# A change to a kernel

A Trainium2 kernel in Tile for eight cores. Each change is traced through the code before it is run; then its result is given, and at the end why.

## The inputs

From the reference program:

~~~python
kernel_name = 'mk_vit_tower_d1_tok_img256_r4_34f72c'
~~~

The reference program's inputs, by name, type and shape, before any split over the cores:

~~~text
x: bfloat16 [16, 1, 128, 512]
L0_tok_W: bfloat16 [64, 64]
L0_tok_b: bfloat16 [64]
L0_tok_pos_embed: bfloat16 [1, 1024, 64]
L0_attn_Wk: bfloat16 [64, 64]
L0_attn_bk: bfloat16 [64]
L0_attn_Wq: bfloat16 [64, 64]
L0_attn_bq: bfloat16 [64]
L0_attn_Wv: bfloat16 [64, 64]
L0_attn_bv: bfloat16 [64]
L0_attn_Wr: bfloat16 [64, 64]
L0_attn_br: bfloat16 [64]
L0_ffn_gate_w: bfloat16 [64, 16]
L0_ffn_gate_b: bfloat16 [16]
L0_ffn_w1: bfloat16 [16, 64, 128]
L0_ffn_w2: bfloat16 [16, 64, 128]
L0_ffn_w3: bfloat16 [16, 128, 64]
~~~

## The kernel

This version passes the check below.

~~~python
from concourse import mybir, bass
from concourse.libnrt import PhysicalAddress
from concourse.replica_groups import get_dma_mask_from_physical, logical_to_physical_core_id
BF = mybir.dt.bfloat16
F32 = mybir.dt.float32
ALU = mybir.AluOpType
ACT = mybir.ActivationFunctionType
AX = mybir.AxisListType
EPS = 1e-5
def input_shard_spec():
    return {"x": (("core_a", "core_b", "hbm"), None, None, None)}
def kernel(tc, ins, outs):
    nc = tc.nc
    out = outs[0]
    from contextlib import ExitStack
    with ExitStack() as st:
        cp = st.enter_context(tc.tile_pool(name="const", bufs=1))
        wp = st.enter_context(tc.tile_pool(name="work", bufs=1))
        rp = st.enter_context(tc.tile_pool(name="rot", bufs=3))
        hp = st.enter_context(tc.tile_pool(name="hps", bufs=1, space=bass.MemoryType.PSUM))
        ps = st.enter_context(tc.tile_pool(name="ps", bufs=6, space=bass.MemoryType.PSUM))
        ET = mybir.EngineType
        st.enter_context(tc.manual_schedule(engines={ET.PE, ET.DVE, ET.Activation, ET.Pool}))
        def bank(dt=F32):
            return ps.tile([128, 512 if dt == F32 else 1024], dt, tag="b", name="b")
        X = cp.tile([128, 8, 128], BF, name="X")
        xs = ins["x"].rearrange("i o (m r) (q f) -> (i o m) q r f", r=8, q=4)
        wst = cp.tile([64, 5, 64], BF, name="wst")
        bqr = cp.tile([1, 64], BF, name="bqr")
        bqb = cp.tile([128, 1], BF, name="bqb")
        bvc = cp.tile([65, 1], BF, name="bvc")
        wrb = cp.tile([65, 64], BF, name="wrb")
        pos = cp.tile([65, 1024], BF, name="pos")
        gw = cp.tile([128, 16], BF, name="gw")
        gb = cp.tile([1, 16], BF, name="gb")
        w1 = cp.tile([128, 16, 128], BF, name="w1")
        w2 = cp.tile([128, 16, 128], BF, name="w2")
        w3 = cp.tile([128, 16, 64], BF, name="w3")
        for q, eng in enumerate((nc.gpsimd, nc.sync, nc.scalar, nc.sync)):
            eng.dma_start(out=X[q:128:4, :, :], in_=xs[:, q, :, :])
        nc.scalar.dma_start(out=wst[:, 0, :], in_=ins["L0_tok_W"][:, :])
        nc.scalar.dma_start(out=pos[0:64, :], in_=ins["L0_tok_pos_embed"].rearrange("o (c j) e -> (o c) (j e)", j=16))
        nc.scalar.preload_act_table_set("natural_log_exp_and_others")
        nc.sync.dma_start(out=pos[64:65, :].rearrange("o (j e) -> o j e", e=64),
                          in_=ins["L0_tok_b"][None, None, :].to_broadcast([1, 16, 64]))
        nc.sync.dma_start(out=wst[:, 1, :], in_=ins["L0_attn_Wk"][:, :])
        nc.sync.dma_start(out=wst[:, 2, :], in_=ins["L0_attn_Wq"][:, :])
        nc.sync.dma_start(out=wst[:, 3, :], in_=ins["L0_attn_Wv"][:, :])
        nc.sync.dma_start(out=wst[:, 4, :], in_=ins["L0_attn_Wr"][:, :])
        nc.sync.dma_start(out=bqr[:], in_=ins["L0_attn_bq"][None, :])
        nc.sync.dma_start(out=bqb[0:64, :], in_=ins["L0_attn_bq"][:, None])
        nc.sync.dma_start(out=bqb[64:128, :], in_=ins["L0_attn_bq"][:, None])
        nc.sync.dma_start(out=bvc[0:64, :], in_=ins["L0_attn_bv"][:, None])
        nc.sync.dma_start(out=wrb[64:65, :], in_=ins["L0_attn_br"][None, :])
        nc.sync.dma_start(out=gb[:], in_=ins["L0_ffn_gate_b"][None, :])
        nc.sync.dma_start(out=gw[0:64, :], in_=ins["L0_ffn_gate_w"][:, :])
        nc.sync.dma_start(out=gw[64:128, :], in_=ins["L0_ffn_gate_w"][:, :])
        for t, n in ((w1, "L0_ffn_w1"), (w2, "L0_ffn_w2")):
            sw = ins[n].rearrange("e d h -> d e h")
            nc.sync.dma_start(out=t[0:64], in_=sw)
            nc.sync.dma_start(out=t[64:128], in_=sw)
        nc.sync.dma_start(out=w3[:], in_=ins["L0_ffn_w3"].rearrange("e h o -> h e o"))
        ones = cp.tile([128, 128], BF, name="ones")
        nc.vector.memset(ones[:], 1.0)
        idf = cp.tile([128, 128], F32, name="idf")
        nc.vector.memset(idf[:], 1.0)
        epst = cp.tile([128, 1], F32, name="epst")
        nc.vector.memset(epst[:], EPS)
        nc.vector.memset(bvc[64:65, :], 1.0)
        mask = cp.tile([128, 16, 8], BF, name="mask")
        nc.vector.memset(mask[:], 1.0)
        sel = cp.tile([128, 8, 128], BF, name="sel")
        nc.vector.memset(sel[:], 1.0)
        id2 = cp.tile([65, 2, 64], BF, name="id2")
        nc.vector.memset(id2[64:65], 1.0)
        bd = cp.tile([128, 4, 128], BF, name="bd")
        nc.vector.memset(bd[:], 0.0)
        selT = cp.tile([128, 1152], BF, name="selT")
        nc.vector.memset(selT[:], 0.0)
        gwf = cp.tile([128, 2, 16], F32, name="gwf")
        nc.vector.memset(gwf[:], 0.0)
        M = cp.tile([128, 128], BF, name="M")
        nc.vector.memset(M[:], 0.0)
        idh = cp.tile([128, 128], BF, name="idh")
        every = [cp.tile([128, 8, 512], BF, name=f"every{i}") for i in range(2)]
        nc.gpsimd.affine_select(out=idf[:], in_=idf[:], compare_op=ALU.is_equal, fill=0.0, base=0,
                                pattern=[[-1, 128]], channel_multiplier=1)
        idb = cp.tile([128, 128], BF, name="idb")
        nc.vector.tensor_copy(idb[:], idf[:])
        nc.vector.tensor_scalar(idh[:], idf[:], 0.5, None, op0=ALU.mult)
        nc.vector.tensor_copy(id2[0:64], idb[0:64, 0:64][:, None, :].to_broadcast([64, 2, 64]))
        wst2 = cp.tile([64, 5, 2, 64], BF, name="wst2")
        nc.gpsimd.affine_select(out=mask[:], in_=mask[:], compare_op=ALU.is_ge, fill=0.0, base=0,
                                pattern=[[-8, 16], [0, 8]], channel_multiplier=1)
        nc.gpsimd.affine_select(out=mask[:], in_=mask[:], compare_op=ALU.is_ge, fill=0.0, base=7,
                                pattern=[[8, 16], [0, 8]], channel_multiplier=-1)
        nc.gpsimd.affine_select(out=sel[:], in_=sel[:], compare_op=ALU.is_ge, fill=0.0, base=7,
                                pattern=[[-128, 8], [-1, 128]], channel_multiplier=8)
        nc.gpsimd.affine_select(out=sel[:], in_=sel[:], compare_op=ALU.is_ge, fill=0.0, base=0,
                                pattern=[[128, 8], [1, 128]], channel_multiplier=-8)
        nc.gpsimd.tensor_copy(selT[:].rearrange("p (c x) -> p c x", x=144)[:, :, 0:16],
                              mask[:, :, 0][:, None, :].to_broadcast([128, 8, 16]))
        nc.gpsimd.tensor_copy(wst2[:, 1:5], wst[:, 1:5, None, :].to_broadcast([64, 4, 2, 64]))
        bqc = cp.tile([128, 1], F32, name="bqc")
        wrT = cp.tile([128, 64], BF, name="wrT")
        nc.vector.tensor_copy(wst2[:, 0:1], wst[:, 0:1, None, :].to_broadcast([64, 1, 2, 64]))
        maskf = mask[:].rearrange("p a b -> p (a b)")
        def warm(n):
            t = bank()
            for _ in range(n):
                nc.tensor.matmul(t[:], ones[:], ones[:][:, None, :].to_broadcast([128, 4, 128]), start=True, stop=True)
        def prep(lo, hi):
            wps = bank(BF)
            for i in range(lo, hi):
                nc.tensor.transpose(wps[:, i * 64:(i + 1) * 64],
                                    wst2[:, i, :, :].rearrange("p a b -> p (a b)"), idb[0:64, 0:64])
            wv = wps[:, 0:320].rearrange("p (i o) -> p i o", o=64)
            m = min(hi, 4)
            eng = nc.vector.tensor_copy if lo == 0 else nc.scalar.copy
            eng(bd[0:64, lo:m, 0:64], wv[0:64, lo:m, :])
            eng(bd[64:128, lo:m, 64:128], wv[64:128, lo:m, :])
            return wv
        warm(9)
        XT = wp.tile([128, 8, 128], BF, name="XT")
        Xr = wp.tile([128, 16, 8, 8], BF, name="Xr")
        xv = X[:].rearrange("p r (j c) -> p j r c", c=8)
        for i in range(2):
            nc.vector.tensor_copy(Xr[:, 8 * i:8 * i + 8], xv[:, 8 * i:8 * i + 8])
        prep(0, 1)
        h = [bank() for i in range(2)]
        xps = [bank(BF) for i in range(2)]
        for j2 in range(8):
            nc.tensor.transpose(xps[j2 // 4][:, (j2 % 4) * 128:(j2 % 4 + 1) * 128],
                                Xr[:, 2 * j2:2 * j2 + 2].rearrange("p j r c -> p (j r c)"), idb[:])
        for i in range(2):
            nc.vector.tensor_copy(XT[:, 4 * i:4 * i + 4, :].rearrange("p a b -> p (a b)"), xps[i][:, 0:512])
        for i in range(2):
            for j2 in range(4):
                nc.tensor.matmul(h[i][:, j2 * 128:(j2 + 1) * 128], XT[:, 4 * i + j2, :], bd[:, 0, :],
                                 start=(j2 == 0), stop=False, skip_group_check=True)
            nc.tensor.matmul(h[i][:], id2[:].rearrange("p a b -> p (a b)"), pos[:, i * 512:(i + 1) * 512],
                             start=False, stop=True, skip_group_check=True)
        class Norm:
            def load(self, src):
                self.src = src
                self.hc = rp.tile([128, 8, 64], F32, name="hc")
                nc.scalar.copy(self.hc[:], src)
            def squares(self):
                self.sq = rp.tile([128, 8, 64], F32, name="sq")
                nc.scalar.activation(self.sq[:], self.src, ACT.Square)
            def sums(self):
                self.s = rp.tile([128, 8], F32, name="s")
                nc.vector.tensor_reduce(self.s[:], self.hc[:], AX.X, ALU.add)
            def mean(self):
                self.m = rp.tile([128, 8], F32, name="m")
                nc.vector.tensor_scalar(self.m[:], self.s[:], 1.0 / 64, None, op0=ALU.mult)
                self.m2 = rp.tile([128, 8], F32, name="m2")
                nc.vector.scalar_tensor_tensor(self.m2[:], self.s[:], 1.0 / 4096, self.s[:], ALU.mult, ALU.mult)
            def center(self, xc):
                self.xc = xc
                nc.gpsimd.tensor_tensor(xc, self.hc[:], self.m[:][:, :, None].to_broadcast([128, 8, 64]), ALU.subtract)
            def square(self):
                self.ss = rp.tile([128, 8], F32, name="ss")
                nc.vector.tensor_reduce(self.ss[:], self.sq[:], AX.X, ALU.add)
            def var(self):
                v = rp.tile([128, 8], F32, name="v")
                nc.vector.scalar_tensor_tensor(v[:], self.ss[:], 1.0 / 64, self.m2[:], ALU.mult, ALU.subtract)
                lnv = rp.tile([128, 8], F32, name="lnv")
                nc.scalar.activation(lnv[:], v[:], ACT.Ln, bias=epst[:])
                self.r = rp.tile([128, 8], F32, name="r")
                nc.scalar.activation(self.r[:], lnv[:], ACT.Exp, scale=-0.5)
            def scale(self, dst, eng=None):
                (eng or nc.vector).tensor_tensor(dst, self.xc, self.r[:][:, :, None].to_broadcast([128, 8, 64]), ALU.mult)
        warm(3)
        xc = wp.tile([128, 16, 64], F32, name="xc")
        xnb = wp.tile([128, 16, 64], BF, name="xnb")
        ln = [Norm(), Norm()]
        for i in range(2):
            ln[i].load(h[i][:].rearrange("p (j e) -> p j e", e=64))
            ln[i].squares()
        h2 = [hp.tile([128, 2, 4, 64], F32, name=f"h2_{i}") for i in range(2)]
        for i in range(2):
            for a in range(2):
                nc.tensor.matmul(h2[i][64 * a:64 * a + 64], id2[:, 0, :],
                                 pos[:, None, (8 * a + 4 * i) * 64:(8 * a + 4 * i + 4) * 64].to_broadcast([65, 2, 256]),
                                 start=True, stop=False, skip_group_check=True)
            for jp in range(2):
                for img in range(2):
                    for a in range(2):
                        nc.tensor.matmul(h2[i][64 * a:64 * a + 64, img, 2 * jp:2 * jp + 2, :],
                                         XT[:, 4 * a + 2 * i + jp, 64 * img:64 * img + 64], bd[:, 0, :],
                                         start=False, stop=False, skip_group_check=True)
        wv = prep(1, 5)
        warm(7)
        ln[0].sums()
        ln[0].mean()
        ln[0].center(xc[:, 0:8, :])
        ln[0].square()
        ln[1].sums()
        ln[0].var()
        ln[1].mean()
        ln[1].center(xc[:, 8:16, :])
        ln[1].square()
        ln[1].var()
        for i in range(2):
            ln[i].scale(xnb[:, 8 * i:8 * i + 8, :])
        nc.scalar.copy(wrT[:], wv[:, 4, :])
        nc.scalar.copy(wrb[0:64, :], wv[0:64, 4, :])
        xnbf = xnb[:].rearrange("p j e -> p (j e)")
        xn = wp.tile([128, 16, 64], F32, name="xn")
        xlo = wp.tile([128, 16, 64], BF, name="xlo")
        for i in range(2):
            hs = slice(8 * i, 8 * i + 8)
            ln[i].scale(xn[:, hs, :], nc.gpsimd)
            nc.gpsimd.tensor_tensor(xlo[:, hs, :], xn[:, hs, :], xnb[:, hs, :], ALU.subtract)
            if i == 0:
                nc.gpsimd.tensor_copy(bqc[:], bqb[:])
        nc.gpsimd.tensor_copy(gwf[0:64, 0, :], gw[0:64, :])
        nc.gpsimd.tensor_copy(gwf[64:128, 1, :], gw[64:128, :])
        for i in range(2):
            nc.gpsimd.memset(every[i][:, 1:8, :].bitcast(F32), 0.0)
        cc = st.enter_context(tc.collective(replica_groups=[list(range(8))], shared_outs=[e[:] for e in every], sems=2))
        nqm = wp.tile([128, 8, 16], BF, name="nqm")
        kmx = wp.tile([128, 2], F32, name="kmx")
        vT = wp.tile([128, 8, 128], BF, name="vT")
        qps, kps, vps = [bank(), bank()], [], []
        for i in range(2):
            nc.tensor.matmul(qps[i][:], ones[0:1, :], bqr[:, None, :].to_broadcast([1, 8, 64]),
                             start=True, stop=False, skip_group_check=True)
        for i in range(2):
            qp = qps[i]
            for c in range(4):
                s0 = (4 * i + c) * 128
                nc.tensor.matmul(qp[:, c * 128:(c + 1) * 128], xnbf[:, s0:s0 + 128], bd[:, 2, :],
                                 start=False, stop=True, skip_group_check=True)
            nc.vector.tensor_reduce(nqm[:, 4 * i:4 * i + 4, :],
                                    qp[:].rearrange("p (c g k) -> p c g k", g=16, k=8), AX.X, ALU.max, negate=True)
            kp = bank()
            nc.tensor.matmul(kp[:], bd[:, 1, :], xnbf[:, i * 512:(i + 1) * 512], start=True, stop=True)
            kps.append(kp)
        def values(i):
            vp = bank()
            for c in range(4):
                s0 = (4 * i + c) * 128
                nc.tensor.matmul(vp[:, c * 128:(c + 1) * 128], xnbf[:, s0:s0 + 128], bd[:, 3, :],
                                 start=(c == 0), stop=True, skip_group_check=True)
            vps.append(vp)
        values(0)
        values(1)
        nqps = bank(BF)
        nc.tensor.transpose(nqps[:, 0:128], nqm[:].rearrange("p c g -> p (c g)"), idb[:])
        nqT = wp.tile([128, 128], BF, name="nqT")
        nc.scalar.copy(nqT[:], nqps[:, 0:128])
        for i in range(2):
            nc.vector.tensor_reduce(kmx[:, i:i + 1], kps[i][:], AX.X, ALU.max)
        nkm = wp.tile([128, 1], F32, name="nkm")
        nc.vector.tensor_reduce(nkm[:], kmx[:], AX.X, ALU.max, negate=True)
        eQ = wp.tile([128, 1024], BF, name="eQ")
        Qn = wp.tile([128, 1024], BF, name="Qn")
        for i in range(2):
            qp = bank()
            nc.tensor.matmul(qp[:], bd[:, 2, :], xnbf[:, i * 512:(i + 1) * 512], start=True, stop=False,
                             skip_group_check=True)
            for c in range(4):
                nc.tensor.matmul(qp[:, c * 128:(c + 1) * 128], sel[:, 4 * i + c, :], nqT[:],
                                 start=False, stop=True, skip_group_check=True)
            nc.scalar.activation(eQ[:, i * 512:(i + 1) * 512], qp[:], ACT.Exp, bias=bqc[:])
        for i in range(2):
            nc.vector.tensor_copy(vT[:, 4 * i:4 * i + 4, :].rearrange("p a b -> p (a b)"), vps[i][:])
        def addT(lhs, rhs, i):
            lv = lhs.rearrange("c (p j) -> c p j", j=16)
            for j4 in range(4):
                for a in range(2):
                    nc.tensor.matmul(h2[i][64 * a:64 * a + 64, :, j4, :], lv[:, :, 8 * a + 4 * i + j4], rhs,
                                     start=False, stop=False, skip_group_check=True)
        def bias(i):
            nc.tensor.matmul(h2[i][:], bvc[:].to_broadcast([65, 128]),
                             wrb[:, None, :].to_broadcast([65, 8, 64]), start=False, stop=False, skip_group_check=True)
        xlof = xlo[:].rearrange("p j e -> p (j e)")
        for i in range(2):
            addT(xnbf, idb[:], i)
        sps = bank()
        for c in range(8):
            nc.tensor.matmul(sps[:, 0:128], selT[:, c * 128:(c + 1) * 128], eQ[:, c * 128:(c + 1) * 128],
                             start=(c == 0), stop=(c == 7))
        eKo = wp.tile([128, 1024], BF, name="eKo")
        eK = wp.tile([128, 8, 128], BF, name="eK")
        ks = wp.tile([128, 2], F32, name="ks")
        kst = wp.tile([128, 1], F32, name="kst")
        rk = wp.tile([128, 1], F32, name="rk")
        ekp = [bank(BF), bank(BF)]
        for i in range(2):
            nc.scalar.activation(eKo[:, i * 512:(i + 1) * 512], kps[i][:], ACT.Exp, bias=nkm[:], accum_out=ks[:, i:i + 1])
        lq = wp.tile([128, 128], F32, name="lq")
        rq = wp.tile([128, 128], BF, name="rq")
        nc.scalar.activation(lq[:], sps[:, 0:128], ACT.Ln)
        nc.scalar.activation(rq[:], lq[:], ACT.Exp, scale=-1.0)
        for i in range(2):
            for c in range(4):
                s0 = (4 * i + c) * 128
                nc.tensor.transpose(ekp[i][:, c * 128:(c + 1) * 128], eKo[:, s0:s0 + 128], idb[:])
            nc.vector.tensor_copy(eK[:, 4 * i:4 * i + 4, :].rearrange("p a b -> p (a b)"), ekp[i][:, 0:512])
            if i == 0:
                bias(0)
                bias(1)
        nc.vector.tensor_tensor(kst[:], ks[:, 0:1], ks[:, 1:2], ALU.add)
        qbs = []
        for i in range(2):
            qb = bank()
            qbs.append(qb)
            for c in range(4):
                nc.tensor.matmul(qb[:, c * 128:(c + 1) * 128], sel[:, 4 * i + c, :], rq[:],
                                 start=(c == 0), stop=True, skip_group_check=True)
        def normQ(i):
            nc.vector.tensor_tensor(Qn[:, i * 512:(i + 1) * 512], eQ[:, i * 512:(i + 1) * 512], qbs[i][:], ALU.mult)
        cps = bank()
        for c in range(8):
            nc.tensor.matmul(cps[:, 0:128], vT[:, c, :], eK[:, c, :], start=(c == 0), stop=(c == 7))
        normQ(0)
        addT(xlof, idb[:], 0)
        cT = wp.tile([128, 128], BF, name="cT")
        nc.vector.tensor_tensor(cT[:], cps[:, 0:128], maskf, ALU.mult)
        nc.vector.reciprocal(rk[:], kst[:])
        normQ(1)
        mps = bank()
        nc.tensor.matmul(mps[:, 0:64], cT[:], wrT[:], start=True, stop=True)
        addT(xlof, idb[:], 1)
        for img in range(2):
            r = slice(64 * img, 64 * img + 64)
            nc.scalar.activation(M[r, r], mps[r, 0:64], ACT.Copy, scale=rk[r])
        gps = bank()
        nc.tensor.matmul(gps[:, 0:16], ones[0:64, :], gw[0:64, :], start=True, stop=True, skip_group_check=True)
        nc.tensor.matmul(gps[:, 16:32], ones[0:1, :], gb[:], start=False, stop=True, skip_group_check=True)
        Gb = cp.tile([128, 2, 1, 16], F32, name="Gb")
        nc.vector.tensor_copy(Gb[:].rearrange("p a o e -> p (a o e)"), gps[:, 0:32])
        for i in range(2):
            addT(Qn[:], M[:], i)
        h = h2
        o = [every[i][:, 0, :] for i in range(2)]
        ov = out.rearrange("(r m) (c a i j) e -> a i m c r (j e)", m=2, a=2, i=2, j=4)
        def core0(arm):
            phys = logical_to_physical_core_id(arm.logical - arm.logical % 8, arm.node_id_4)
            return PhysicalAddress.from_phys(phys, node_id=arm.node_id_4)
        def finished(i):
            nc.scalar.copy(o[i], hv2[i].rearrange("p j e -> p (j e)"))
        def gather(i):
            if i:
                for a in range(2):
                    nc.sync.dma_start(out=ov[a, i, :, :, 0].rearrange("m c x -> c m x"),
                                      in_=o[i][64 * a:64 * a + 64].rearrange("c (m x) -> c m x", m=2))
            for arm in tc.SwitchCoreId([ET.Pool], n=512):
                rank, to = arm.logical % 8, core0(arm)
                if rank:
                    cc.remote_dma(every[i][:, rank, :], o[i], remote_sem=cc.sems[i], pid=to.pnc, routing_id=to.rid,
                                  dma_engine_mask=get_dma_mask_from_physical(arm.pa.phys, to.phys))
                else:
                    cc.wait_entry_barrier(synchronizes=[every[i][:]])
                    inc = 0
                    for r in range(1, 8):
                        phys = logical_to_physical_core_id(arm.logical + r, arm.node_id_4)
                        inc += bin(get_dma_mask_from_physical(phys, to.phys)).count("1")
                    cc.wait_inc(cc.sems[i], inc, acquire=[every[i][:]])
            for a in range(2):
                for m in range(2):
                    eng = nc.scalar if i and m else nc.sync
                    eng.dma_start(out=ov[a, i, m, :, i:8], in_=every[i][64 * a:64 * a + 64, i:8, m * 256:(m + 1) * 256])
        dp = st.enter_context(tc.tile_pool(name="dram", bufs=1, space=bass.MemoryType.DRAM))
        NPE = 6
        xTf, xTb, dbc, x2, gates, lps = [], [], [], [], [], []
        for i in range(2):
            xTf.append(wp.tile([128, 512], F32, name=f"xTf{i}"))
            xTb.append(wp.tile([128, 512], BF, name=f"xTb{i}"))
            dbc.append(wp.tile([128, 16, 512], BF, name=f"dbc{i}"))
            x2.append(wp.tile([128, 8, 64], BF, name=f"x2_{i}"))
            gates.append(wp.tile([128, 8, 16], BF, name=f"gates{i}"))
        ths, ges, Ls, mG, pbs = {}, {}, {}, {}, {}
        def raw(i):
            tp = bank()
            hf = n2[i].hc[:].rearrange("p j e -> p (j e)")
            for j2 in range(4):
                nc.tensor.transpose(tp[:, j2 * 128:(j2 + 1) * 128], hf[:, j2 * 128:(j2 + 1) * 128], idf[:])
            nc.scalar.copy(xTf[i][:], tp[:])
        def turn(i):
            tp = bank(BF)
            x2f = x2[i][:].rearrange("p j e -> p (j e)")
            for j2 in range(4):
                nc.tensor.transpose(tp[:, j2 * 128:(j2 + 1) * 128], x2f[:, j2 * 128:(j2 + 1) * 128], idb[:])
            return lambda: nc.scalar.copy(xTb[i][:], tp[:, 0:512])
        def logits(i):
            lps.append(bank())
            for j2 in range(4):
                nc.tensor.matmul(lps[i][:, j2 * 32:(j2 + 1) * 32], xTf[i][:, j2 * 128:(j2 + 1) * 128],
                                 gwf[:].rearrange("p a b -> p (a b)"), start=(j2 == 0), stop=True, skip_group_check=True)
        def offset(i):
            mG[i] = rp.tile([128, 8, 16], F32, name="mG")
            nc.gpsimd.tensor_tensor(mG[i][:], n2[i].m[:][:, :, None].to_broadcast([128, 8, 16]),
                                    Gb[:, 0].to_broadcast([128, 8, 16]), ALU.mult)
        def normed(i, part):
            if part == 0:
                Ls[i] = rp.tile([128, 8, 16], F32, name="Ls")
                nc.vector.tensor_tensor(Ls[i][:], lps[i][:, 0:128].rearrange("p (j e) -> p j e", e=16), mG[i][:],
                                        ALU.subtract)
            elif part == 1:
                nc.vector.tensor_tensor(Ls[i][:], Ls[i][:], n2[i].r[:][:, :, None].to_broadcast([128, 8, 16]), ALU.mult)
            else:
                nc.vector.tensor_tensor(Ls[i][:], Ls[i][:], Gb[:, 1].to_broadcast([128, 8, 16]), ALU.add)
        mxs, tss = {}, {}
        def top(i):
            mxs[i] = mx = rp.tile([128, 8, 8], F32, name="mx")
            for j in range(8):
                nc.vector.max(mx[:, j, :], Ls[i][:, j, :])
        def gating_a(i, fill=()):
            fill = list(fill) + [lambda: None] * 3
            Lv, mx = Ls[i][:], mxs[i]
            sm = rp.tile([128, 8], F32, name="sm")
            nc.vector.tensor_tensor(sm[:], mx[:, :, 0], mx[:, :, 1], ALU.add)
            fill[0]()
            tss[i] = t = rp.tile([128, 8, 16], F32, name="t")
            nc.vector.scalar_tensor_tensor(t[:], sm[:][:, :, None].to_broadcast([128, 8, 16]), -0.5, Lv,
                                           ALU.mult, ALU.add)
            fill[1]()
        def chosen(i):
            ges[i] = ge = rp.tile([128, 8, 16], F32, name="ge")
            nc.vector.tensor_tensor(ge[:], Ls[i][:], mxs[i][:, :, 1:2].to_broadcast([128, 8, 16]), ALU.is_ge)
        def tanh(i):
            ths[i] = th = rp.tile([128, 8, 16], F32, name="th")
            nc.scalar.activation(th[:], tss[i][:], ACT.Tanh)
        def gating_b(i):
            nc.vector.scalar_tensor_tensor(gates[i][:], ths[i][:], 1.0, ges[i][:], ALU.add, ALU.mult)
        def gating_c(i):
            dps = bank()
            nc.tensor.matmul(dps[:, 0:128], gates[i][:].rearrange("p j e -> p (j e)"), idh[:], start=True, stop=True)
            dT = rp.tile([128, 128], BF, name="dT")
            nc.vector.tensor_copy(dT[:], dps[:, 0:128])
            dd = dp.tile([2, 16, 4, 128], BF, name=f"dd{i}")
            nc.sync.dma_start(out=dd[:].rearrange("b e a c -> a b e c"), in_=dT[:])
            for lo, hi in ((0, 4), (4, 8), (8, 16)) if i else ((NPE, 8), (8, 12), (12, 16)):
                for par in range(2):
                    src = dd[par, lo:hi].rearrange("e a c -> (e a c)")[None, :].to_broadcast([64, (hi - lo) * 512])
                    nc.sync.dma_start(out=dbc[i][64 * par:64 * par + 64, lo:hi, :].rearrange("p e f -> p (e f)"), in_=src)
        def spread(i, e):
            pb = bank()
            for j in range(8):
                par = j % 2
                nc.tensor.matmul(pb[64 * par:64 * par + 64, (j // 2) * 128:(j // 2 + 1) * 128],
                                 gates[i][:, j, e:e + 1].to_broadcast([128, 64]), idh[:],
                                 start=True, stop=True, skip_group_check=True)
            if e < 2:
                pbs[e] = pb
            else:
                nc.scalar.copy(dbc[i][:, e, :], pb[:])
        n2 = [Norm(), Norm()]
        hv2 = [h[i][:].rearrange("p a j e -> p (a j) e") for i in range(2)]
        xc2 = wp.tile([128, 16, 64], F32, name="xc2")
        n2[0].load(hv2[0])
        n2[0].squares()
        raw(0)
        n2[1].load(hv2[1])
        n2[1].squares()
        warm(2)
        n2[0].sums()
        n2[0].mean()
        n2[0].center(xc2[:, 0:8, :])
        n2[0].square()
        offset(0)
        n2[0].var()
        n2[1].sums()
        n2[1].mean()
        logits(0)
        raw(1)
        n2[0].scale(x2[0][:], nc.gpsimd)
        offset(1)
        n2[1].center(xc2[:, 8:16, :])
        warm(3)
        normed(0, 0)
        n2[1].square()
        normed(0, 1)
        n2[1].var()
        normed(0, 2)
        nc.scalar.preload_act_table_set("silu_and_others")
        logits(1)
        copy0 = turn(0)
        top(0)
        normed(1, 0)
        gating_a(0, [lambda: normed(1, 1)])
        tanh(0)
        chosen(0)
        normed(1, 2)
        copy0()
        gating_b(0)
        n2[1].scale(x2[1][:], nc.gpsimd)
        warm(4)
        steps = [(i, e) for i in range(2) for e in range(16)]
        n = len(steps)
        av, bv, sv, hv = {}, {}, {}, {}
        def first(k):
            i, e = steps[k]
            av[k] = [bank(), bank()]
            for par in range(2):
                r = slice(64 * par, 64 * par + 64)
                nc.tensor.matmul(av[k][par][:], w1[r, e, :], xTb[i][r, :], start=True, stop=True)
        def gated(k):
            i, e = steps[k]
            if k < 2:
                xd = xds[k]
            else:
                xd = rp.tile([128, 512], BF, name="xd", bufs=5)
                nc.gpsimd.tensor_tensor(xd[:], xTb[i][:], dbc[i][:, e, :], ALU.mult)
            bv[k] = [bank(), bank()]
            for par in range(2):
                r = slice(64 * par, 64 * par + 64)
                nc.tensor.matmul(bv[k][par][:], w2[r, e, :], xd[r, :], start=True, stop=True)
        def silu(k):
            sv[k] = []
            for par in range(2):
                s1 = rp.tile([128, 512], BF, name="s1", bufs=6)
                nc.scalar.activation(s1[:], av[k][par][:], ACT.Silu)
                sv[k].append(s1)
        def hidden(k):
            hv[k] = []
            for par in range(2):
                hd = rp.tile([128, 512], BF, name="hd", bufs=6)
                hb = bv[k][par]
                if (2 * k + par) % 6 == 5:
                    hb = rp.tile([128, 512], BF, name="hb", bufs=2)
                    nc.scalar.copy(hb[:], bv[k][par][:])
                nc.vector.tensor_tensor(hd[:], hb[:], sv[k][par][:], ALU.mult)
                hv[k].append(hd)
        def second(k):
            i, e = steps[k]
            for par in range(2):
                for j2 in range(4):
                    nc.tensor.matmul(hv2[i][:, 2 * j2 + par, :], hv[k][par][:, j2 * 128:(j2 + 1) * 128], w3[:, e, :],
                                     start=False, stop=(e == 15), skip_group_check=True)
        xds = []
        gating_c(0)
        spread(0, 0)
        spread(0, 2)
        spread(0, 1)
        for e in range(2):
            xd = rp.tile([128, 512], BF, name=f"xd{e}", bufs=1)
            nc.vector.tensor_tensor(xd[:], xTb[0][:], pbs[e][:], ALU.mult)
            xds.append(xd)
        first(0)
        silu(0)
        top(1)
        spread(0, 3)
        gated(0)
        first(1)
        hidden(0)
        gated(1)
        silu(1)
        gating_a(1)
        spread(0, 4)
        hidden(1)
        first(2)
        second(0)
        gated(2)
        silu(2)
        tanh(1)
        chosen(1)
        spread(0, 5)
        hidden(2)
        first(3)
        second(1)
        for k in range(3, n):
            gated(k)
            if k + 1 < n:
                first(k + 1)
            silu(k)
            hidden(k)
            second(k - 1)
            if k == 3:
                gating_b(1)
            elif k == 4:
                gating_c(1)
            elif k == 6:
                copy1 = turn(1)
            elif k == 7:
                copy1()
            elif k == 18:
                finished(0)
            elif k == 23:
                gather(0)
        second(n - 1)
        finished(1)
        gather(1)
~~~

## The check

Each version is built for the chip and then run in the instruction-level simulator with its race detector on. The run must end, and the outputs must be finite and agree with the reference within bounds. A version can fail by a data race, a semaphore race, a deadlock, NaN or inf, wrong values, a read of memory that it has not written, or a refusal by the build. The simulator fills memory that was never written with NaN and refuses most reads of bytes that still belong to an earlier tile. Tile gives a tile its slot at its first write; tiles of one tag take their slots in the order in which the code first writes them, while other ready work may be reordered; a deadlock over slots is found when the kernel is built. The race detector takes semaphore waits and drains, with what follows from them, as order. Queue order serves between TensorE's matmuls and transposes, except in the row-tile case below; on another engine it does not order a compute instruction's write after an earlier compute instruction's read, whatever the distance. It also counts as data races, when nothing orders them, two engines on one PSUM bank and 32-partition quadrant, reads included; two matmuls from different row tiles of one tiling mode into one bank and quadrant; and two Pool instructions in which different Q7 cores both read or both write the same 16 partitions, the cores being counted from each operand's start partition. A wait on an engine's compute instruction covers its earlier compute instructions. Most reads of SBUF or PSUM bytes last written under another tensor's name are refused, padding included.

## Change 1, to the kernel above

~~~diff
--- before.py
+++ after.py
@@ -82,7 +82,7 @@
         M = cp.tile([128, 128], BF, name="M")
         nc.vector.memset(M[:], 0.0)
         idh = cp.tile([128, 128], BF, name="idh")
-        every = [cp.tile([128, 8, 512], BF, name=f"every{i}") for i in range(2)]
+        every = [cp.tile([128, 8, 256 if p else 512], BF, name=f"every{p}") for p in range(3)]
         nc.gpsimd.affine_select(out=idf[:], in_=idf[:], compare_op=ALU.is_equal, fill=0.0, base=0,
                                 pattern=[[-1, 128]], channel_multiplier=1)
         idb = cp.tile([128, 128], BF, name="idb")
@@ -217,9 +217,9 @@
                 nc.gpsimd.tensor_copy(bqc[:], bqb[:])
         nc.gpsimd.tensor_copy(gwf[0:64, 0, :], gw[0:64, :])
         nc.gpsimd.tensor_copy(gwf[64:128, 1, :], gw[64:128, :])
-        for i in range(2):
+        for i in range(3):
             nc.gpsimd.memset(every[i][:, 1:8, :].bitcast(F32), 0.0)
-        cc = st.enter_context(tc.collective(replica_groups=[list(range(8))], shared_outs=[e[:] for e in every], sems=2))
+        cc = st.enter_context(tc.collective(replica_groups=[list(range(8))], shared_outs=[e[:] for e in every], sems=3))
         nqm = wp.tile([128, 8, 16], BF, name="nqm")
         kmx = wp.tile([128, 2], F32, name="kmx")
         vT = wp.tile([128, 8, 128], BF, name="vT")
@@ -336,18 +336,23 @@
         for i in range(2):
             addT(Qn[:], M[:], i)
         h = h2
-        o = [every[i][:, 0, :] for i in range(2)]
+        o = [e[:, 0, :] for e in every]
         ov = out.rearrange("(r m) (c a i j) e -> a i m c r (j e)", m=2, a=2, i=2, j=4)
         def core0(arm):
             phys = logical_to_physical_core_id(arm.logical - arm.logical % 8, arm.node_id_4)
             return PhysicalAddress.from_phys(phys, node_id=arm.node_id_4)
-        def finished(i):
-            nc.scalar.copy(o[i], hv2[i].rearrange("p j e -> p (j e)"))
+        def finished(p):
+            if p == 0:
+                nc.scalar.copy(o[0], hv2[0].rearrange("p j e -> p (j e)"))
+            elif p == 1:
+                nc.scalar.copy(o[1], hv2[1][:, 0:4, :].rearrange("p j e -> p (j e)"))
+            else:
+                nc.scalar.copy(o[2][:, 0:128], hv2[1][:, 4:6, :].rearrange("p j e -> p (j e)"))
+                nc.vector.tensor_copy(o[2][:, 128:256], hv2[1][:, 6:8, :].rearrange("p j e -> p (j e)"))
         def gather(i):
             if i:
                 for a in range(2):
-                    nc.sync.dma_start(out=ov[a, i, :, :, 0].rearrange("m c x -> c m x"),
-                                      in_=o[i][64 * a:64 * a + 64].rearrange("c (m x) -> c m x", m=2))
+                    nc.sync.dma_start(out=ov[a, 1, i - 1, :, 0], in_=o[i][64 * a:64 * a + 64])
             for arm in tc.SwitchCoreId([ET.Pool], n=512):
                 rank, to = arm.logical % 8, core0(arm)
                 if rank:
@@ -361,9 +366,13 @@
                         inc += bin(get_dma_mask_from_physical(phys, to.phys)).count("1")
                     cc.wait_inc(cc.sems[i], inc, acquire=[every[i][:]])
             for a in range(2):
-                for m in range(2):
-                    eng = nc.scalar if i and m else nc.sync
-                    eng.dma_start(out=ov[a, i, m, :, i:8], in_=every[i][64 * a:64 * a + 64, i:8, m * 256:(m + 1) * 256])
+                if i:
+                    eng = nc.scalar if a and i == 2 else nc.sync
+                    eng.dma_start(out=ov[a, 1, i - 1, :, 1:8], in_=every[i][64 * a:64 * a + 64, 1:8, :])
+                else:
+                    for m in range(2):
+                        nc.sync.dma_start(out=ov[a, 0, m, :, :],
+                                          in_=every[0][64 * a:64 * a + 64, :, m * 256:(m + 1) * 256])
         dp = st.enter_context(tc.tile_pool(name="dram", bufs=1, space=bass.MemoryType.DRAM))
         NPE = 6
         xTf, xTb, dbc, x2, gates, lps = [], [], [], [], [], []
@@ -490,26 +499,36 @@
         gating_b(0)
         n2[1].scale(x2[1][:], nc.gpsimd)
         warm(4)
-        steps = [(i, e) for i in range(2) for e in range(16)]
+        NL = 3
+        steps = [[(i, e, par, None) for par in range(2)] for i in range(2) for e in range(16 - NL * i)]
+        last = [(1, e, None, m) for m in range(2) for e in range(16 - NL, 16)]
+        steps += [last[2 * u:2 * u + 2] for u in range(NL)]
         n = len(steps)
-        av, bv, sv, hv = {}, {}, {}, {}
+        av, bv, sv, hv, xdv = {}, {}, {}, {}, {}
+        def parts(par, m):
+            if m is None:
+                return [(par, slice(0, 512), slice(0, 512))]
+            return [(q, slice(256 * q, 256 * q + 256), slice(256 * m, 256 * m + 256)) for q in range(2)]
+        def project(k, w, src):
+            b = [bank(), bank()]
+            for u, (i, e, par, m) in enumerate(steps[k]):
+                for q, to, cols in parts(par, m):
+                    r = slice(64 * q, 64 * q + 64)
+                    nc.tensor.matmul(b[u][:, to], w[r, e, :], src(i, e)[r, cols], start=True, stop=True,
+                                     skip_group_check=True)
+            return b
         def first(k):
-            i, e = steps[k]
-            av[k] = [bank(), bank()]
-            for par in range(2):
-                r = slice(64 * par, 64 * par + 64)
-                nc.tensor.matmul(av[k][par][:], w1[r, e, :], xTb[i][r, :], start=True, stop=True)
+            av[k] = project(k, w1, lambda i, e: xTb[i])
         def gated(k):
-            i, e = steps[k]
-            if k < 2:
-                xd = xds[k]
-            else:
-                xd = rp.tile([128, 512], BF, name="xd", bufs=5)
-                nc.gpsimd.tensor_tensor(xd[:], xTb[i][:], dbc[i][:, e, :], ALU.mult)
-            bv[k] = [bank(), bank()]
-            for par in range(2):
-                r = slice(64 * par, 64 * par + 64)
-                nc.tensor.matmul(bv[k][par][:], w2[r, e, :], xd[r, :], start=True, stop=True)
+            for i, e, par, m in steps[k]:
+                if (i, e) in xdv:
+                    continue
+                if i == 0 and e < 2:
+                    xdv[i, e] = xds[e]
+                else:
+                    xdv[i, e] = xd = rp.tile([128, 512], BF, name="xd", bufs=5)
+                    nc.gpsimd.tensor_tensor(xd[:], xTb[i][:], dbc[i][:, e, :], ALU.mult)
+            bv[k] = project(k, w2, lambda i, e: xdv[i, e])
         def silu(k):
             sv[k] = []
             for par in range(2):
@@ -527,11 +546,15 @@
                 nc.vector.tensor_tensor(hd[:], hb[:], sv[k][par][:], ALU.mult)
                 hv[k].append(hd)
         def second(k):
-            i, e = steps[k]
-            for par in range(2):
-                for j2 in range(4):
-                    nc.tensor.matmul(hv2[i][:, 2 * j2 + par, :], hv[k][par][:, j2 * 128:(j2 + 1) * 128], w3[:, e, :],
-                                     start=False, stop=(e == 15), skip_group_check=True)
+            for u, (i, e, par, m) in enumerate(steps[k]):
+                for q, to, cols in parts(par, m):
+                    for c in range((cols.stop - cols.start) // 128):
+                        nc.tensor.matmul(hv2[i][:, 2 * (cols.start // 128 + c) + q, :],
+                                         hv[k][u][:, to.start + c * 128:to.start + c * 128 + 128], w3[:, e, :],
+                                         start=False, stop=(e == 15), skip_group_check=True)
+                if (i, e, m) == (1, 15, 0):
+                    finished(1)
+                    gather(1)
         xds = []
         gating_c(0)
         spread(0, 0)
@@ -583,5 +606,5 @@
             elif k == 23:
                 gather(0)
         second(n - 1)
-        finished(1)
-        gather(1)
+        finished(2)
+        gather(2)
~~~

### Trace

1. Diff in order.
 - `every` goes from two [128,8,512] bf16 tiles to three: `every0` at 512 columns, `every1` and `every2` at 256.
 - The Pool memset loop runs over three tiles, and `sems=2` becomes `sems=3`.
 - `o` has three slices. `finished(p)` copies half banks of `h2[1]` for p = 1 and 2, with one of the copies on VectorE.
 - `gather` writes `ov[a, 1, i - 1, ...]` for i = 1, 2 and the full `ov[a, 0, m]` for i = 0.
 - `steps` becomes a list of pairs of (i, e, par, m). `parts`, `project`, `first` and `gated` are rewritten over tag `b` PSUM tiles and tag `xd` tiles.
 - `second` is reindexed and calls `finished(1)`, `gather(1)` from inside.
 - The tail calls `finished(2)`, `gather(2)`.

2. Space. `every` before: 2 × 8 × 512 × 2 = 16384 bytes per partition. After: 8192 + 4096 + 4096 = 16384. There is no growth. PSUM still holds two `hp` banks and six `ps` banks, eight in all.

3. Does every byte of the new `every` tiles have a writer before it is read? The memset covers `every[i][:, 1:8, :]` for i = 0, 1, 2. The bitcast to F32 divides 256 bf16 evenly. Slot 0 is written by `finished`: `o[1]` takes 4 × 64 = 256 columns, and `o[2]` takes two pieces of 128. All 256 columns of each are covered.

4. Step list by hand. For i = 0 there are 16 entries, k = 0..15. For i = 1 there are `16 - 3` = 13, k = 16..28. `last` is (m0: 13, 14, 15), (m1: 13, 14, 15), cut into pairs: k = 29 is (13,m0),(14,m0); k = 30 is (15,m0),(13,m1); k = 31 is (14,m1),(15,m1). So n = 32, as before, and the hooks at k = 3, 4, 6, 7, 18, 23 keep their places. `finished(0)` at k = 18 follows `second(17)`, while the last i = 0 step is k = 15, so `h2[0]` is complete.

5. Are the `xd` lifetimes within five slots? `xdv` holds the tiles of e = 13, 14, 15 of i = 1 from k = 29 to k = 31. Nothing allocates tag `xd` after e = 15, made at k = 30. Three live tiles fit. `gated(31)` finds both keys in `xdv` and makes no new tile. The two special tiles for i = 0, e < 2 come from `xds`, which is filled before `gated(0)`.

6. `project` for an ordinary step, say k = 5: the pair is (0,5,0,None),(0,5,1,None). `parts` gives `(par, 0:512, 0:512)`. Bank `b[0]` receives only the matmul with `r = 0:64`, and `b[1]` only the one with `r = 64:128`. Each row half has its own bank.

7. `project` for k = 29, u = 0, (1,13,None,0): `parts` returns `(0, 0:256, 0:256)` and `(1, 256:512, 0:256)`. The loop issues
 `nc.tensor.matmul(b[u][:, to], w[r, e, :], ...)` with `r = 0:64` into `b[0][:, 0:256]`, then with `r = 64:128` into `b[0][:, 256:512]`.
 The tile is [128,512] F32, 2048 bytes, one bank. Both outputs have 128 partitions, so both touch all four quadrants of that bank.

8. Are those two writes ordered? The stationary operands start at partitions 0 and 64 with K = 64, so the two matmuls sit in different row tiles of the same tiling mode. The Trainium skill's PSUM page says different row tiles may not access one PSUM bank at the same time, that the ISA cannot restrict this, and that software must synchronise them. It reports error 1004 at four or more fp32 columns; here there are 256. The disjoint columns do not help, because the rule goes by bank and quadrant.

9. Does anything between the two order them? They are adjacent matmuls on the TensorE queue, with no wait or drain between. Both go to one tile, and their columns are disjoint. Tile leaves two TensorE instructions on queue order alone, and the check says queue order does not serve across row tiles. `skip_group_check=True` concerns accumulation groups and adds no wait. The race therefore stands in `first(29)`, and again in `gated(29)` and in k = 30 and 31, for both u: twelve pairs.

10. Would the values be hurt apart from the collision? `start=True` on the second matmul clears bits over the bank and leaves data, as the same page states. Each column is written once, so the sums would be right if the writes were kept apart.

11. `second` for k = 30, u = 0: m = 0 gives c = 0, 1, q = 0, 1, with hv2 indices 2c + q = 0..3 and lhsT columns 0, 128, 256, 384. That matches `to.start + c * 128`. For m = 1 the indices are 4..7. Here K = 128, so there is only one row tile. `finished(1)` reads indices 0..3 after e = 15, m0; all earlier e were added by k = 29.

12. Does that ScalarE read meet the later matmuls of (13,m1) in the same bank `h2[1]`? It is one tensor on two engines, which Tile serialises by bank. The ScalarE and VectorE reads in `finished(2)` are serialised by the same tracking.

13. `gather(1)` inside `second(30)` comes after `gated(31)`, so the Pool queue has no multiply left behind core 0's `wait_inc`. Each gather uses its own `cc.sems[i]`, i < 3. Destination shapes: `ov[a, 1, i - 1, :, 0]` is [64,256] and `o[i][64 * a:64 * a + 64]` is [64,256]. For `1:8` both sides are [64,7,256]. For i = 0, `ov[a, 0, m, :, :]` is [64,8,256], equal to its source. No cycle appears here.

14. Weighing. Space, slots, shapes and output indices close. The one fault is the split of a single bank between row halves 0:64 and 64:128 in `project` when `m` is not None. It does not depend on the schedule, since the pair is adjacent on one queue and has no wait. No build refusal or deadlock is seen that would come before it. The forecast is a data race reported as a PSUM conflict between row tiles, first at `first(29)`.

Verdict before the run: it fails with a data race (chance of passing: 4 in 100).

### Result

The version failed with a data race.

~~~text
concourse.bass_interp.WorkerRaceCondition: Worker process crashed during simulation: 3 (exit code 1)
Worker 3 raised bass_rust.PsumBankConflict: PSUM bank conflict (core 2): PE WRITE(b_2063) and the earlier PE WRITE(b_2063) both use PSUM bank 5, partitions 0-31, and nothing orders them: the earlier instruction is PE instruction #1172 and engine PE is only synchronized with PE instructions through #1144. PSUM collision: two Tensor Engine matmuls from different row tiles (stationary operands at SBUF partitions 0 and 64, tiling mode 64x128) write the same PSUM bank quadrant (partitions 0-127 and 0-127) without ordering. The PE array runs different row tiles of one tiling mode concurrently; on tr [cut]
Prior Instruction I-2065 :  PE Matmult wait:S[DVE_88]>=147 out=[dt.float32@b_2063_set:[[512, 128], [1, 256]]] in=[dt.bfloat16@xTb1_511_set:[[512, 64], [1, 256]], dt.bfloat16@w1_120_set+1664:[[2048, 64], [1, 128]]] start_tensor_calc=True stop_tensor_calc=True tile_size=(64, 128) tile_position=(0, 0) ldweights=False  layer=timed_kernel
Current Instruction I-2066 :  PE Matmult out=[dt.float32@b_2063_set+256:[[512, 128], [1, 256]]] in=[dt.bfloat16@xTb1_511_set+32768:[[512, 64], [1, 256]], dt.bfloat16@w1_120_set+132736:[[2048, 64], [1, 128]]] start_tensor_calc=True stop_tensor_calc=True tile_size=(64, 128) tile_position=(64, 0) ldweights=False  update:S[PE_88]+=2 layer=timed_kernel
Prior Instruction Traceback:
File "kernel.py", line 592, in kernel
first(k + 1)
File "kernel.py", line 521, in first
av[k] = project(k, w1, lambda i, e: xTb[i])
File "kernel.py", line 517, in project
nc.tensor.matmul(b[u][:, to], w[r, e, :], src(i, e)[r, cols], start=True, stop=True,
~~~

## Trying a fix

Steps 7 to 9 found it: I-2065, row tile (0, 0), and I-2066, row tile (64, 0), write `b_2063` at offsets 0 and 256, bank 5; PE #1172 lies past the synchronized #1144. The repair gives each row half its own bank and separates the pair's entries by columns.

~~~diff
--- before.py
+++ after.py
@@ -506,14 +506,14 @@
         n = len(steps)
         av, bv, sv, hv, xdv = {}, {}, {}, {}, {}
-        def parts(par, m):
+        def parts(u, par, m):
             if m is None:
                 return [(par, slice(0, 512), slice(0, 512))]
-            return [(q, slice(256 * q, 256 * q + 256), slice(256 * m, 256 * m + 256)) for q in range(2)]
+            return [(q, slice(256 * u, 256 * u + 256), slice(256 * m, 256 * m + 256)) for q in range(2)]
         def project(k, w, src):
             b = [bank(), bank()]
             for u, (i, e, par, m) in enumerate(steps[k]):
-                for q, to, cols in parts(par, m):
+                for q, to, cols in parts(u, par, m):
                     r = slice(64 * q, 64 * q + 64)
-                    nc.tensor.matmul(b[u][:, to], w[r, e, :], src(i, e)[r, cols], start=True, stop=True,
+                    nc.tensor.matmul(b[q][:, to], w[r, e, :], src(i, e)[r, cols], start=True, stop=True,
                                      skip_group_check=True)
             return b
@@ -548,8 +548,8 @@
         def second(k):
             for u, (i, e, par, m) in enumerate(steps[k]):
-                for q, to, cols in parts(par, m):
+                for q, to, cols in parts(u, par, m):
                     for c in range((cols.stop - cols.start) // 128):
                         nc.tensor.matmul(hv2[i][:, 2 * (cols.start // 128 + c) + q, :],
-                                         hv[k][u][:, to.start + c * 128:to.start + c * 128 + 128], w3[:, e, :],
+                                         hv[k][q][:, to.start + c * 128:to.start + c * 128 + 128], w3[:, e, :],
                                          start=False, stop=(e == 15), skip_group_check=True)
                 if (i, e, m) == (1, 15, 0):
~~~

Bank `b[q]` now sees only row half q: entry u fills columns 256u to 256u + 255, and `second` reads `hv[k][q]` at the same place. Silu and product stay elementwise, ordinary steps keep `par` equal to u, and tile counts do not change. The second `start=True` in a bank clears bits, not data. What remains is a hidden fault in the three gathers or in the early `finished(1)` inside `second(30)`; the traced lines show none. Chance of passing: 86 in 100.

The patched version passed the check.

The run confirms that one bank per row half removes the conflict, and that the gathers and the early `finished(1)` raise no other failure; the patched version was not run on a chip. The patch cures the fault and adds no wait between the two row tiles. It gives up one overlap: in `second(30)`, expert 15's first half now reads both `hv[30]` tiles, which also carry expert 13's second half, before `finished(1)`.

## Why change 1 failed

By the Trainium skill's PSUM page, different row tiles may not write one bank and quadrant at the same time, and software must order them; queue order is not enough. Before the change `av[k][par]` and `bv[k][par]` gave each row half its own bank. A chip would be harmed: the page measured error 1004 at four or more fp32 columns, and here each write has 256.

The trace in hindsight. The forecast was right, and steps 7 to 9 decided it. Recounts hold: 32 steps, k = 29 as the first split, 16384 bytes before and after, and 3 steps × 2 projections × 2 banks = 12 pairs.

Step 13 is false where it takes a multiply behind core 0's `wait_inc` as a danger to be ruled out: by default `wait_inc` executes nothing and holds no engine, and this core's later accesses to the `acquire=` buffers wait. The verdict did not rest on it.

The patched version keeps the three tiles, three semaphores and three gathers and passes, so what steps 3, 12 and 13 found sound there raises no failure.

To carry over. When matmuls that use only part of the array's rows are repacked to share an output bank, list the start partition of the stationary operand for every writer of that bank: writers from different row tiles of one tiling mode, as at 0 and 64 here, race in a shared 32-partition quadrant, even on disjoint columns of one TensorE queue, unless something beyond queue order orders them.
